# A change to a kernel

A Trainium2 kernel in raw Bass. Each change is traced through the code before it is run; then its result is given, and at the end why.

## The inputs

From the reference program:

~~~python
kernel_name = 'mk_adj_ffn_d2_adj_r2_0c82df'
~~~

The reference program's inputs, by name, type and shape:

~~~text
x: float32 [8, 1024, 128]
adj: int32 [8, 1024, 1024]
L0_gnn_W: float32 [256, 128]
L0_gnn_b: float32 [128]
L0_ffn_Wg: float32 [128, 8]
L0_ffn_bg: float32 [8]
L0_ffn_W1: float32 [8, 128, 512]
L0_ffn_b1: float32 [8, 512]
L0_ffn_W2: float32 [8, 512, 128]
L0_ffn_b2: float32 [8, 128]
L1_gnn_Wq: float32 [128, 128]
L1_gnn_Wk: float32 [128, 128]
L1_gnn_Wv: float32 [128, 128]
L1_gnn_Wo: float32 [128, 128]
L1_gnn_bo: float32 [128]
L1_ffn_router_w1: float32 [128, 64]
L1_ffn_router_b1: float32 [64]
L1_ffn_router_w2: float32 [64, 6]
L1_ffn_router_b2: float32 [6]
L1_ffn_expert_w1: float32 [6, 128, 128]
L1_ffn_expert_b1: float32 [6, 128]
L1_ffn_expert_w2: float32 [6, 128, 128]
L1_ffn_expert_b2: float32 [6, 128]
L1_ffn_expert_w3: float32 [6, 128, 128]
L1_ffn_expert_b3: float32 [6, 128]
~~~

## The kernel

This version passes the check below. Parts that the changes do not touch are left out, as marked.

~~~python
from contextlib import ExitStack
import concourse.bass as bass
from concourse import mybir
F32 = mybir.dt.float32
BF16 = mybir.dt.bfloat16
F16 = mybir.dt.float16
U8 = mybir.dt.uint8
I32 = mybir.dt.int32
U32 = mybir.dt.uint32
ALU = mybir.AluOpType
ACT = mybir.ActivationFunctionType
AX = mybir.AxisListType
GRAPHS, NODES, C = 8, 1024, 128
P = 128
TILES = NODES // P
HALF = 512
HTILES = HALF // P
SLOTS = 25
TOP = 32
ROUNDS = TOP // 8
ROWS = NODES + 1
E0, HID0 = 8, 512
HC = HID0 // P
E1, RH = 6, 64
EP = 8
HEADS, D = 8, 16
PARTS = 3
PAIRS = 6
QPART = [0, 1, 0, 1, 2, 0]
KPART = [0, 0, 1, 1, 0, 2]
SROWS = PAIRS * D
GH = 4
BIG = float(2 ** 30)
LOWEST = -3.0e38
EPS = 1e-5
ORDER0 = [(hf, e) for hf in range(2) for e in range(E0)]
FINDS_EARLY = 20
ORDER1 = [(hf, e) for hf in range(2) for e in range(E1)]
UNITS_LATE = 2
def spread(main, extra):
    s, done = [], 0
    for n, step in enumerate(main):
        s.append(step)
        upto = (n + 1) * len(extra) // len(main)
        s += extra[done:upto]
        done = upto
    return s + extra[done:]
def schedule(att, unit, near, load):
    scores = []
    if att:
        for t in range(TILES):
            scores.append(("mask", t))
            if t + 1 < TILES:
                scores.append(("load_mask", t + 1))
            scores += [("s", t, h) for h in range(HEADS)]
    finds = []
    if near:
        for t in range(TILES):
            finds += [("find", t, 0), ("find", t, 1)]
            if t + 2 < TILES:
                finds.insert(len(finds) - 1, ("load_adj", t + 2))
            if t > 0:
                finds.append(("pmax", t - 1))
        finds.append(("pmax", TILES - 1))
    def experts0(mine):
        s = []
        for k in range(len(mine) + 1):
            if k < len(mine):
                s += [("up0", mine[k], c) for c in range(HC)]
            if k > 0:
                s += [("down0", mine[k - 1], tt) for tt in range(HTILES)] + [("acc0", mine[k - 1])]
        return s
    units = list(range(len(ORDER0))) if unit else []
    late = units[len(units) - UNITS_LATE:] if att and unit else []
    early = units[:len(units) - len(late)]
    groups = [(qh, g) for qh in range(2) for g in range(2)]
    second = []
    if att:
        second = [("mparts",), ("mT",)]
        for n, (qh, g) in enumerate(groups):
            for kc in range(TILES):
                second.append(("st", qh, g, kc))
                if kc == 1 and n > 0:
                    second.append(("fin", *groups[n - 1]))
                if kc == 3 and n == 2:
                    second.append(("proj", 0))
                if kc > 0:
                    second.append(("av", qh, g, kc - 1))
            second.append(("av", qh, g, TILES - 1))
        second += [("fin", 1, 1), ("proj", 1)]
    s = []
    main = spread(experts0(early), scores) if early else scores
    if not main:
        s += finds
    elif not second:
        s += spread(main, finds)
    else:
        cut = FINDS_EARLY if finds else 0
        s += spread(main, finds[:cut]) + second[:2]
        s += spread(second[2:], finds[cut:])
    u = [experts0([k]) for k in late] if late else []
    if att:
        s += [("x2",), ("lnv", 3)]
    s += u[0] if u else []
    if att:
        s += [("ln", 3), ("t1",)]
    s += sum(u[1:], [])
    chain = []
    if near:
        s += [("bias",)] if not unit else []
    if att:
        s += [("cha", 1)]
    if unit:
        s += [("take",)]
    if near:
        s += [("load_res",), ("gnn",)]
    if att:
        s += [("chb", 1)]
    if unit:
        s += [("lnv", 2), ("ln", 2)]
    if att:
        s += [("chc", 1)]
    if unit:
        chain += [("qT",)]
    if near:
        chain += [("gnn_add",), ("lnv", 1)]
    if unit:
        chain += [("qk", 0)]
    if near:
        chain += [("ln", 1)]
    if unit:
        chain += [("qk", 1)]
    if near:
        chain += [("t0",)]
    if unit:
        chain += [("v",)]
    if load:
        chain += [("load_x",)]
    if near:
        chain += [("cha", 0), ("chb", 0), ("chc", 0)]
    if load:
        chain += [("lnv", 0), ("ln", 0), ("store_x",), ("next_adj", 0), ("next_adj", 1)]
    if unit:
        chain += [("next_mask",)]
    experts1 = []
    if att:
        n1 = len(ORDER1)
        for k in range(n1 + 3):
            if k < n1:
                experts1.append(("u1", k))
            if 1 <= k <= n1:
                experts1.append(("u2", k - 1))
            if 2 <= k <= n1 + 1:
                experts1.append(("y1", k - 2))
            if k >= 3:
                experts1.append(("acc1", k - 3))
    s += spread(experts1, chain) if experts1 else chain
    if att:
        s.append(("store",))
    if load and not near:
        s.append(("load_w",))
    return s
def signals(step):
    k = step[0]
    H = lambda *key: [("H", key, 1)]
    Y = lambda *key: [("Y", key, 1)]
# ... lines 167 to 180 left out
    if k == "store_x":
        return [("tab", step, 16)]
    if k in ("load_adj", "next_adj"):
        return [(f"adj{step[1] % 2}", step, 16)]
    if k in ("load_mask", "next_mask"):
        return [("adjm", step, 16)]
    if k == "mask":
        return [("adjmf", step, 1)]
    if k == "find":
        return [("adjf", step, 1)] if step[2] == 0 else [("idx", step, 1)]
    if k == "pmax":
        return [(f"gat{step[1] % 2}", step, 16 * SLOTS), ("gf", step, 1), ("aggr", step, 1)]
    if k == "qT":
        return H("ta", 0) + H("ta", 1) + H("tq", 0) + H("tq", 1)
    if k == "qk":
        i = step[1]
        return (H("qk", i, 0) + H("qk", i, 1) + [("q1", ("q1", i, 0), 1), ("q1", ("q1", i, 1), 1),
                ("parts", step, 1), ("pd", step, 16), ("stack", step, 16 * PAIRS)])
    if k == "v":
        return H("v", 0) + H("v", 1)
    if k == "t0":
        return H("t0", 0) + H("t0", 1) + Y("lg0")
    if k == "t1":
        return H("t1", 0) + H("t1", 1) + H("r1", 0) + H("r1", 1) + Y("lg1")
    if k == "cha":
        return ([("dl", ("sm",), 1), ("ed", ("sm",), 1)] if step[1] == 1 else []) + [("dl", step, 1), ("ed", step, 1)]
    if k == "chb":
        return [("wts", step, 1)] + H("wT", step[1])
    if k == "chc":
        return H("b", step[1], 0) + H("b", step[1], 1)
    if k == "up0":
        return H(*step)
    if k == "down0":
        return Y("y0", step[1]) if step[2] == HTILES - 1 else []
    if k == "s":
        return [("A", step, 1)]
    if k == "mparts":
        return [("mp", step, 1)]
    if k == "mT":
        return Y("mT", 0) + Y("mT", 1) + [("ms", step, 16 * PARTS)]
    if k == "st":
        return [("A", (*step, pr), 1) for pr in range(2)]
    if k == "av":
        return Y("av", step[1], step[2]) if step[3] == TILES - 1 else []
    if k == "fin":
        return H("ctx", step[1], step[2])
    if k == "proj":
        return H("ctxT", step[1]) + H("proj", step[1])
    if k in ("u1", "u2"):
        return H(*step)
# ... lines 231 to 235 left out
BANKS = {"A": 2, "H": 2, "Y": 2}
class Pass:
    def __init__(self, before, att, unit, near, load):
        self.att, self.unit, self.near, self.load = att, unit, near, load
        self.steps = schedule(att, unit, near, load)
# ... lines 241 to 243 left out
        for step in self.steps:
# ... lines 245 to 257 left out
    def after(self, times):
        if times > 1:
            assert all((self.ring[n] - self.start["ring"].get(n, 0)) % BANKS[n] == 0 for n in self.ring)
        end = {n: self.start.get(n, 0) + times * c for n, c in self.count.items()}
        return {**self.start, **end, "ring": self.ring}
def graph_kernel(nc, x, adj, gW, gb, Wg, bg, W1, b1, W2, b2, Wq, Wk, Wv, Wo, bo,
                 rw1, rb1, rw2, rb2, ew1, eb1, ew2, eb2, ew3, eb3, out):
    ctx = ExitStack()
    with ctx:
        def sb(name, shape, dt=F32):
            return ctx.enter_context(nc.sbuf_tensor(name, shape, dt))
        def sem(name):
            return ctx.enter_context(nc.semaphore(name))
        table = nc.dram_tensor("table", (ROWS, C), F32, kind="Internal").ap()
        parts_dram = nc.dram_tensor("parts_dram", (2, PARTS, P, NODES), BF16, kind="Internal").ap()
# ... lines 273 to 299 left out
        keeps = [sb(f"keep{i}", [P, TILES]) for i in range(3)]
        G = sb("G", [P, 2, SLOTS, C])
# ... lines 302 to 305 left out
        XT = sb("XT", [P, NODES])
        XT2 = sb("XT2", [P, NODES])
        XB = sb("XB", [P, NODES])
# ... lines 309 to 324 left out
        wts = [sb(f"wts{i}", [P, P // EP, EP]) for i in range(2)]
        WT = sb("WT", [2 * TILES * EP, P])
# ... lines 327 to 329 left out
        HB = sb("HB", [P, 2, HC, HALF])
        adjm = sb("adjm", [P, NODES], I32)
        drop = sb("drop", [P, TILES])
        mask = sb("mask", [P, TILES, NODES], BF16)
        QS = sb("QS", [P, HEADS, NODES], BF16)
        KS = sb("KS", [P, HEADS, NODES], BF16)
        VS = sb("VS", [P, TILES, HEADS * (D + 1) + 32 - (D + 1)])
        VH = VS[:, :, 0:HEADS * (D + 1)].rearrange("p t (h e) -> p t h e", e=D + 1)
        parts = sb("parts", [P, PARTS, NODES], BF16)
        junk = parts[:, 0, :]
        MX = sb("MX", [P, HEADS, TILES])
# ... lines 341 to 346 left out
        XF = mask[:, 0:2, :].rearrange("p a n -> p (a n)").bitcast(F32)
        XQ = HB[:, 1, 0:2, :].rearrange("p a (t c) -> p (a t) c", c=C)
        rest = tmp
        CT = tmp
        ctxn = xn[:, 0:HTILES, :]
        ring_banks = {
            "A": [ctx.enter_context(nc.psum_tensor(f"PA{i}", [P, NODES], F32)) for i in range(2)],
            "H": [ctx.enter_context(nc.psum_tensor(f"PH{i}", [P, HALF], F32)) for i in range(2)],
            "Y": [ctx.enter_context(nc.psum_tensor(f"PY{i}", [P, HALF], F32)) for i in range(2)],
# ... lines 356 to 363 left out
        S = {name: sem(words) for name, words in {
# ... lines 365 to 383 left out
        def over_passes(eng, body):
            for g, ps in passes:
                if g == 0:
                    with eng.Fori(0, GRAPHS - 3) as b:
                        body(ps, b, b)
                else:
                    body(ps, 0, g)
        def reached(ps, turn, name, key=None):
            here = ps.place[name, key] if key is not None else 0
            return turn * ps.count.get(name, 0) + (ps.start.get(name, 0) + here)
        def at(ps, turn, name, key=None):
            return S[name], reached(ps, turn, name, key)
        def psum(ps, key):
            return ring_banks[ps.bank[key][0]][int(ps.bank[key][1])]
        def ring_place(ps, turn, key):
            name = ps.bank[key]
            return name, turn * ps.count[name] + (ps.start[name] + ps.place["bank", key])
        def is_free(ps, turn, key):
            name, v = ring_place(ps, turn, key)
            return free[name], v - 1
        def is_taken(ps, turn, key):
            name, v = ring_place(ps, turn, key)
            return free[name], v
        def is_full(ps, turn, key):
            name, v = ring_place(ps, turn, key)
            return full[name], v - 1
        def filled(ps, key):
            return full[ps.bank[key]], 1
        def emptied(ps, key):
            return free[ps.bank[key]], 1
# ... lines 414 to 419 left out
        block = ctx.enter_context(nc.Block())
        def held_by(eng, pad, pool=False):
            if pool:
                eng.tensor_tensor(pad[0:1, 0:1], pad[0:1, 1:2], pad[0:1, 2:3], ALU.add)
                eng.drain()
            else:
                eng.memset(pad[0:1, 0:1], 0.0)
# ... lines 427 to 446 left out
        N_LOADS = 16 * (len(loads) + len(late_loads))
        N_CONST = 6
        @block.sync
        def _(sp):
            sp.wait_ge(s_const, N_CONST)
            sp.dma_start(table[NODES:ROWS, :], zrows).then_inc(S["out"], 16)
            def body(ps, turn, b):
                for step in ps.steps:
                    kind = step[0]
                    if kind == "load_x":
                        if ps.near:
                            sp.wait_ge(*is_taken(ps, turn, ("xn", 1)))
                        sp.dma_start(xn0[:, :, :], x_v[b + 3, :, :, :]).then_inc(S["xin"], 16)
                    elif kind == "load_w":
                        for dst, src in loads + late_loads:
                            sp.dma_start(dst, src).then_inc(s_w, 16)
                    elif kind == "load_res":
                        if ps.unit:
                            sp.wait_ge(*at(ps, turn, "took", ("take",)))
                        sp.dma_start(res_n[:, :, :], x_v[b + 2, :, :, :]).then_inc(S["resx"], 16)
                    elif kind == "store_x":
                        sp.wait_ge(*at(ps, turn, "xn0", ("ln", 0)))
                        sp.dma_start(table[0:NODES, :].rearrange("(t p) c -> p t c", p=P),
                                     xn0[:, :, :]).then_inc(S["tab"], 16)
                    elif kind == "load_adj":
                        t = step[1]
                        sp.wait_ge(*at(ps, turn, "adjf", ("find", t - 2, 0)))
                        sp.dma_start(adj_sb[:, t % 2, :], adj_v[b + 2, t, :, :]).then_inc(S[f"adj{t % 2}"], 16)
                    elif kind == "next_adj":
                        t = step[1]
                        if ps.near:
                            sp.wait_ge(*at(ps, turn, "adjf", ("find", TILES - 1, 0)))
                        sp.dma_start(adj_sb[:, t, :], adj_v[b + 3, t, :, :]).then_inc(S[f"adj{t}"], 16)
                    elif kind == "load_mask":
                        t = step[1]
                        sp.wait_ge(*at(ps, turn, "adjmf", ("mask", t - 1)))
                        sp.dma_start(adjm[:, :], adj_v[b, t, :, :]).then_inc(S["adjm"], 16)
                    elif kind == "next_mask":
                        if ps.att:
                            sp.wait_ge(*at(ps, turn, "adjmf", ("mask", TILES - 1)))
                        sp.dma_start(adjm[:, :], adj_v[b + 1, 0, :, :]).then_inc(S["adjm"], 16)
                    elif kind == "qk":
                        i = step[1]
                        sp.wait_ge(*at(ps, turn, "parts", step))
                        sp.dma_start(parts_dram[i, :, :, :].rearrange("k p n -> p k n"),
                                     parts[:, :, :]).then_inc(S["pd"], 16)
                        sp.wait_ge(*at(ps, turn, "pd", step))
                        stack, which = ((QS, QPART), (KS, KPART))[i]
                        for j, k in enumerate(which):
                            sp.dma_start(stack[D * j:D * j + D, :, :],
                                         parts_v[i, k, :, :, :]).then_inc(S["stack"], 16)
                    elif kind == "mT":
                        sp.wait_ge(*is_taken(ps, turn, ("mT", 1)))
                        for k in range(PARTS):
                            sp.dma_start(QS[SROWS + k:SROWS + k + 1, :, :].rearrange("o h n -> o (h n)"),
                                         mT[0:HEADS * TILES, k, :]).then_inc(S["ms"], 16)
                    elif kind == "store":
                        sp.wait_ge(*is_taken(ps, turn, ("y1", len(ORDER1) - 1)))
                        sp.dma_start(out_v[b, :, :, :], res_f).then_inc(S["out"], 16)
            over_passes(sp, body)
            sp.wait_ge(S["out"], 16 * GRAPHS + 16)
        @block.gpsimd
        def _(pool):
            pool.memset(ident[:, :], 0.0).then_inc(s_ident, 1)
            pool.memset(identb[:, :], 0.0).then_inc(s_ident, 1)
            pool.memset(pool_pad[:, :], 0.0).then_inc(s_ident, 1)
            pool.memset(tmp[:, 0:2 * P], 0.0).then_inc(s_const, 1)
            pool.memset(bias_diag[:, :, :], 0.0).then_inc(s_const, 1)
            pool.iota(countdown[:, :], pattern=[[-1, NODES]], base=NODES, channel_multiplier=0,
                      allow_small_or_imprecise_dtypes=True).then_inc(s_const, 1)
            pool.iota(eidx[:, :, :], pattern=[[0, TILES], [1, EP]], base=0, channel_multiplier=0,
                      allow_small_or_imprecise_dtypes=True).then_inc(s_const, 1)
            pool.wait_ge(s_ident, 3)
            for m in (ident, identb):
                pool.affine_select(out=m[:, :], in_=m[:, :], compare_op=ALU.not_equal, fill=1.0,
                                   base=0, pattern=[[-1, P]], channel_multiplier=1).then_inc(s_const, 1)
            pool.wait_ge(s_const, N_CONST)
            pool.wait_ge(S["out"], 16)
            def body(ps, turn, b):
                if ps.near:
                    pool.wait_ge(*at(ps, turn, "tab"))
                    for t in range(TILES):
                        pool.wait_ge(*at(ps, turn, "idx", ("find", t, 1)))
                        held_by(pool, pool_pad, True)
                        if t >= 2:
                            pool.wait_ge(*at(ps, turn, "gf", ("pmax", t - 2)))
                            held_by(pool, pool_pad, True)
                        for s in range(SLOTS):
                            pool.indirect_dma_start(
                                G[:, t % 2, s, :], None, table,
                                bass.IndirectOffsetOnAxis(slot_idx[:, t, s:s + 1], axis=0),
                                bounds_check=ROWS - 1, oob_is_err=False).then_inc(S[f"gat{t % 2}"], 16)
            over_passes(pool, body)
        @block.vector
        def _(dve):
            def settle(ins):
                dve.drain()
                return ins
            def moments(ps, turn, i):
                if i == 0:
                    dve.wait_ge(*at(ps, turn, "xin", ("load_x",)))
                src = (xn0, res_n, res_b, res_b)[i]
                for t in range(TILES):
                    dve.bn_stats(st[:, t, :], src[:, t, :])
                dve.drain()
                for t in range(TILES):
                    dve.bn_aggr(mv[:, t, :], st[:, t, :])
                dve.drain()
                settle(dve.tensor_scalar(sd[:, :], mv[:, :, 1], EPS, None, ALU.add).then_inc(S["var"], 1))
            def norm(ps, turn, step):
                i = step[1]
                src, dst = ((xn0, xn0), (res_n, xn), (res_b, xn), (res_b, xn))[i]
                if i == 1 and ps.unit:
                    dve.wait_ge(*is_taken(ps, turn, ("tq", 1)))
                    held_by(dve, dve_pad)
                if i == 2 and ps.att:
                    dve.wait_ge(*is_taken(ps, turn, ("t1", 1)))
                    held_by(dve, dve_pad)
                dve.wait_ge(*at(ps, turn, "sq", step))
                settle(dve.reciprocal(rstd[:, :], sq[:, :]))
                for t in range(TILES):
                    ins = dve.tensor_scalar(dst[:, t, :], src[:, t, :], mv[:, t, 0:1], rstd[:, t:t + 1],
                                            ALU.subtract, ALU.mult)
                if i == 2:
                    dve.drain()
                    for t in range(TILES):
                        ins = dve.tensor_scalar(XQ[:, t, :], xn[:, t, :], keeps[1][:, t:t + 1], None, ALU.mult)
                ins.then_inc(S["xn0" if i == 0 else "xn"], 1)
                dve.drain()
            def find(ps, turn, t, part):
                tp = top[:, t % 2, :]
                if part == 0:
                    dve.wait_ge(*at(ps, turn, f"adj{t % 2}", ("load_adj", t) if t >= 2 else None))
                    settle(dve.scalar_tensor_tensor(out=score[:, :], in0=adj_sb[:, t % 2, :], scalar=0,
                                                    in1=countdown[:, :], op0=ALU.not_equal,
                                                    op1=ALU.mult).then_inc(S["adjf"], 1))
                for r in (range(0, 2) if part == 0 else range(2, ROUNDS)):
                    settle(dve.max(tp[:, 8 * r:8 * r + 8], score[:, :]))
                    if r < ROUNDS - 1:
                        settle(dve.match_replace(score[:, :], tp[:, 8 * r:8 * r + 8], score[:, :], 0.0))
                if part == 1:
                    dve.tensor_scalar(slot_idx[:, t, :], tp[:, 0:SLOTS], -1.0, float(NODES),
                                      ALU.mult, ALU.add).then_inc(S["idx"], 1)
                    dve.tensor_scalar(keeps[2][:, t:t + 1], tp[:, 0:1], 0.0, None, ALU.is_gt)
                    settle(dve.tensor_scalar(floor[:, t:t + 1], tp[:, SLOTS:SLOTS + 1], 0.0, LOWEST,
                                             ALU.is_gt, ALU.mult))
            def pool_max(ps, turn, t):
                dve.wait_ge(*at(ps, turn, f"gat{t % 2}", ("pmax", t)))
                settle(dve.tensor_reduce(out=agg[:, t, :], in_=G[:, t % 2, :, :].rearrange("p s c -> p c s"),
                                         axis=AX.X, op=ALU.max).then_inc(S["gf"], 1))
                settle(dve.tensor_scalar(agg[:, t, :], agg[:, t, :], floor[:, t:t + 1], None,
                                         ALU.max).then_inc(S["aggr"], 1))
            def gnn_add(ps, turn):
                dve.wait_ge(*at(ps, turn, "resx", ("load_res",)))
# ... lines 601 to 614 left out
            def two_best(ps, turn, step):
                layer = step[1]
                if layer == 0:
                    dve.wait_ge(*is_full(ps, turn, ("lg0",)))
                    ins = dve.tensor_tensor(lg[:, :, 0:E0],
                                            psum(ps, ("lg0",))[:, 0:TILES * E0].rearrange("p (t e) -> p t e", e=E0),
                                            bg_b[:, :].unsqueeze(1).to_broadcast([P, TILES, E0]), ALU.add)
                    ins.then_inc(*emptied(ps, ("lg0",)))
                    dve.drain()
                    values = lg
                else:
                    dve.wait_ge(*is_full(ps, turn, ("lg1",)))
                    ins = dve.tensor_tensor(lg[:, :, 0:E1],
                                            psum(ps, ("lg1",))[:, 0:TILES * E1].rearrange("p (t e) -> p t e", e=E1),
                                            rb2_b[:, :].unsqueeze(1).to_broadcast([P, TILES, E1]), ALU.add)
                    ins.then_inc(*emptied(ps, ("lg1",)))
                    dve.drain()
                    settle(dve.tensor_reduce(out=dlt[:, :], in_=lg[:, :, 0:E1], axis=AX.X, op=ALU.max))
# ... lines 633 to 653 left out
            def weigh(ps, turn, step):
                layer = step[1]
                dve.wait_ge(*at(ps, turn, "ed", ("cha", layer)))
                settle(dve.tensor_scalar(w1st[:, :], ed[:, :], 1.0, None, ALU.add))
                settle(dve.reciprocal(w1st[:, :], w1st[:, :]))
                settle(dve.tensor_tensor(w2nd[:, :], ed[:, :], w1st[:, :], ALU.mult))
                for i, w in enumerate((w1st, w2nd)):
                    dve.tensor_tensor(pick[:, i, :, :], pick[:, i, :, :],
                                      w[:, :].unsqueeze(2).to_broadcast([P, TILES, EP]), ALU.mult)
                dve.drain()
                settle(dve.tensor_tensor(wts[layer][:, layer * TILES:(layer + 1) * TILES, :], pick[:, 0, :, :], pick[:, 1, :, :],
                                         ALU.add).then_inc(S["wts"], 1))
            def add_biases(ps, turn, step):
                layer = step[1]
                key = ("wT", layer)
                dve.wait_ge(*is_full(ps, turn, key))
                mine = slice(layer * TILES * EP, (layer + 1) * TILES * EP)
                dve.tensor_copy(WT[mine, :], psum(ps, key)[mine, 0:P]).then_inc(*emptied(ps, key))
                dve.drain()
                res = (res_n, res_f)[layer]
                for hf in range(2):
                    key = ("b", layer, hf)
                    dve.wait_ge(*is_full(ps, turn, key))
                    ins = dve.tensor_tensor(res[:, htiles[hf], :], res[:, htiles[hf], :],
                                            psum(ps, key)[:, :].rearrange("p (t c) -> p t c", c=C), ALU.add)
                    ins.then_inc(*emptied(ps, key))
                dve.drain()
            def combine(ps, turn, layer, i):
                hf, e = (ORDER0, ORDER1)[layer][i]
                res = (res_n, res_f)[layer]
                key = (f"y{layer}", i)
                dve.wait_ge(*is_full(ps, turn, key))
                for tt in range(HTILES):
                    t = hf * HTILES + tt
                    ins = dve.scalar_tensor_tensor(out=res[:, t, :], in0=psum(ps, key)[:, tt * C:(tt + 1) * C],
                                                   scalar=wts[layer][:, layer * TILES + t, e:e + 1], in1=res[:, t, :],
                                                   op0=ALU.mult, op1=ALU.add)
                ins.then_inc(*emptied(ps, key))
                dve.drain()
# ... lines 693 to 710 left out
            dve.memset(KS[SROWS:SROWS + PARTS, :, :], 1.0)
            dve.memset(mparts[:, :, :], 0.0)
            dve.memset(lg[:, :, :], -1.0)
            dve.memset(pr_sb[:, :, :], -1.0)
            for w in wts:
                dve.memset(w[:, :, :], 0.0)
            for k in keeps:
                dve.memset(k[:, :], 0.0)
            dve.drain()
            dve.memset(VH[:, :, :, D:D + 1], 1.0)
            dve.drain()
            def body(ps, turn, b):
                for i in range(2):
                    settle(dve.tensor_copy(keeps[i][:, :], keeps[i + 1][:, :]))
                settle(dve.tensor_scalar(drop[:, :], keeps[0][:, :], -BIG, None, ALU.mult))
                for step in ps.steps:
                    kind = step[0]
                    if kind == "lnv":
                        moments(ps, turn, step[1])
                    elif kind == "ln":
                        norm(ps, turn, step)
                    elif kind == "bias":
                        dve.wait_ge(s_btp, 1)
                        settle(dve.tensor_copy(bias_T[:, :], ring_banks["Y"][0][:, 0:P]).then_inc(s_bt, 1))
                    elif kind == "find":
                        find(ps, turn, step[1], step[2])
                    elif kind == "pmax":
                        pool_max(ps, turn, step[1])
                    elif kind == "gnn_add":
                        gnn_add(ps, turn)
                    elif kind == "cha":
                        two_best(ps, turn, step)
                    elif kind == "chb":
                        weigh(ps, turn, step)
                    elif kind == "chc":
                        add_biases(ps, turn, step)
                    elif kind == "acc0":
                        combine(ps, turn, 0, step[1])
                    elif kind == "acc1":
                        combine(ps, turn, 1, step[1])
                    elif kind == "x2":
                        settle(dve.tensor_copy(res_f, res_b[:, :, :]))
                    elif kind == "take":
                        settle(dve.tensor_copy(res_b[:, :, :], res_n[:, :, :]).then_inc(S["took"], 1))
                    elif kind == "qk":
                        split_parts(ps, turn, step[1])
                    elif kind == "mask":
                        t = step[1]
                        if t == TILES // 2:
                            dve.wait_ge(*at(ps, turn, "out"))
                            held_by(dve, dve_pad)
                        dve.wait_ge(*at(ps, turn, "adjm", ("load_mask", t) if t >= 1 else None))
                        settle(dve.tensor_scalar(mask[:, t, :], adjm[:, :], 0, drop[:, t:t + 1],
                                                 ALU.is_le, ALU.mult).then_inc(S["adjmf"], 1))
                    elif kind == "s":
                        _, t, h = step
# ... lines 767 to 822 left out
        def _(act):
            def copy_out(dst, ps, turn, key):
                act.wait_ge(*is_full(ps, turn, key))
                act.activation(dst, psum(ps, key)[:, :], ACT.Copy).then_inc(*emptied(ps, key))
            def body(ps, turn, b):
                for step in ps.steps:
                    kind = step[0]
                    if kind == "lnv":
                        act.wait_ge(*at(ps, turn, "var", ("ln", step[1])))
                        act.activation(sq[:, :], sd[:, :], ACT.Sqrt).then_inc(S["sq"], 1)
                    elif kind == "gnn":
# ... lines 834 to 866 left out
                    elif kind == "up0":
# ... lines 868 to 870 left out
                        act.activation(HB[:, i % 2, c, :], psum(ps, step)[:, :], ACT.Gelu,
                                               bias=bias_T[:, e * HC + c:e * HC + c + 1]).then_inc(*emptied(ps, step))
                    elif kind == "st":
                        _, qh, g, kc = step
# ... lines 875 to 882 left out
                    elif kind == "t1":
                        for hf in range(2):
                            copy_out(XF[:, half[hf]], ps, turn, ("t1", hf))
                        for hf in range(2):
                            key = ("r1", hf)
                            act.wait_ge(*is_full(ps, turn, key))
                            act.activation(XT2[0:RH, half[hf]], psum(ps, key)[0:RH, :], ACT.Relu,
                                                   bias=bias_T[0:RH, RB1:RB1 + 1]).then_inc(*emptied(ps, key))
                    elif kind in ("u1", "u2"):
                        j = step[1]
# ... lines 893 to 895 left out
                        act.activation(HB[:, 0, k + j % 2, :], psum(ps, step)[:, :], ACT.Relu,
                                               bias=bias_T[:, col + e:col + e + 1]).then_inc(*emptied(ps, step))
            over_passes(act, body)
        @block.tensor
        def _(pe):
            def transposes(ps, turn, key, src, hf):
                pe.wait_ge(*is_free(ps, turn, key))
                for tt in range(HTILES):
                    ins = pe.transpose(psum(ps, key)[:, tt * P:(tt + 1) * P], src[:, hf * HTILES + tt, :], ident[:, :])
                ins.then_inc(*filled(ps, key))
            def rows_times(ps, turn, key, srcT, hf, weight):
                pe.wait_ge(*is_free(ps, turn, key))
                for tt in range(HTILES):
                    t = hf * HTILES + tt
                    ins = pe.matmul(psum(ps, key)[:, tt * C:(tt + 1) * C], srcT[:, t * P:(t + 1) * P], weight,
                                    start=True, stop=True)
                ins.then_inc(*filled(ps, key))
            def body(ps, turn, b):
                for step in ps.steps:
# ... lines 915 to 920 left out
                    elif kind == "gnn":
                        pe.wait_ge(*at(ps, turn, "xn0"))
                        pe.wait_ge(*at(ps, turn, "aggr", ("pmax", TILES - 1)))
                        for hf in range(2):
                            transposes(ps, turn, ("xn", hf), xn0, hf)
# ... lines 926 to 936 left out
                    elif kind == "qT":
                        pe.wait_ge(*at(ps, turn, "xn", ("ln", 2)))
                        for hf in range(2):
                            transposes(ps, turn, ("ta", hf), xn, hf)
# ... lines 941 to 955 left out
                    elif kind == "t0":
                        pe.wait_ge(*at(ps, turn, "xn", ("ln", 1)))
                        for hf in range(2):
                            transposes(ps, turn, ("t0", hf), xn, hf)
                        pe.wait_ge(*is_taken(ps, turn, ("t0", 0)))
                        pe.wait_ge(*is_taken(ps, turn, ("t0", 1)))
                        pe.wait_ge(*is_free(ps, turn, ("lg0",)))
                        for t in range(TILES):
                            ins = pe.matmul(psum(ps, ("lg0",))[:, t * E0:(t + 1) * E0], XT[:, t * P:(t + 1) * P],
                                            Wg_sb[:, :], start=True, stop=True)
                        ins.then_inc(*filled(ps, ("lg0",)))
                    elif kind == "chb":
                        layer = step[1]
                        pe.wait_ge(*at(ps, turn, "wts", step))
                        key = ("wT", layer)
                        pe.wait_ge(*is_free(ps, turn, key))
                        pe.transpose(psum(ps, key)[:, 0:P], wts[layer][:, :, :].rearrange("p t e -> p (t e)"),
                                     ident[:, :]).then_inc(*filled(ps, key))
                    elif kind == "chc":
                        layer = step[1]
                        pe.wait_ge(*is_taken(ps, turn, ("wT", layer)))
                        for hf in range(2):
                            key = ("b", layer, hf)
                            pe.wait_ge(*is_free(ps, turn, key))
                            first_row = (2 * layer + hf) * HTILES * EP
                            rows = slice(first_row, first_row + HTILES * EP)
                            pe.matmul(psum(ps, key)[:, :], WT[rows, :],
                                      bias_diag[rows, :, :].rearrange("k t c -> k (t c)"),
                                      start=True, stop=True).then_inc(*filled(ps, key))
                    elif kind == "up0":
                        _, i, c = step
                        hf, e = ORDER0[i]
                        pe.wait_ge(*is_free(ps, turn, step))
                        pe.matmul(psum(ps, step)[:, :], W1_sb[:, e, c * P:(c + 1) * P], XT[:, half[hf]],
                                         start=True, stop=True).then_inc(*filled(ps, step))
                    elif kind == "down0":
                        _, i, tt = step
                        hf, e = ORDER0[i]
                        key = ("y0", i)
                        if tt == 0:
                            for c in (HC - 2, HC - 1):
                                pe.wait_ge(*is_taken(ps, turn, ("up0", i, c)))
                            pe.wait_ge(*is_free(ps, turn, key))
                        for c in range(HC):
                            ins = pe.matmul(psum(ps, key)[:, tt * C:(tt + 1) * C],
                                            HB[:, i % 2, c, tt * P:(tt + 1) * P], W2_sb[:, e, c, :],
                                            start=(c == 0), stop=(c == HC - 1))
                        if tt == HTILES - 1:
# ... lines 1004 to 1067 left out
                    elif kind == "t1":
                        pe.wait_ge(*at(ps, turn, "xn", ("ln", 3)))
                        for hf in range(2):
                            transposes(ps, turn, ("t1", hf), xn, hf)
                        for hf in range(2):
                            pe.wait_ge(*is_taken(ps, turn, ("t1", hf)))
                            key = ("r1", hf)
                            pe.wait_ge(*is_free(ps, turn, key))
                            pe.matmul(psum(ps, key)[0:RH, :], rw1_sb[:, :], XF[:, half[hf]],
                                             start=True, stop=True).then_inc(*filled(ps, key))
                        pe.wait_ge(*is_taken(ps, turn, ("r1", 0)))
                        pe.wait_ge(*is_taken(ps, turn, ("r1", 1)))
                        pe.wait_ge(*is_free(ps, turn, ("lg1",)))
                        for t in range(TILES):
                            ins = pe.matmul(psum(ps, ("lg1",))[:, t * E1:(t + 1) * E1], XT2[0:RH, t * P:(t + 1) * P],
                                            rw2_sb[:, :], start=True, stop=True)
                        ins.then_inc(*filled(ps, ("lg1",)))
                    elif kind == "u1":
                        hf, e = ORDER1[step[1]]
# ... lines 1087 to 1107 left out
_INS = ['x', 'adj', 'L0_gnn_W', 'L0_gnn_b', 'L0_ffn_Wg', 'L0_ffn_bg', 'L0_ffn_W1', 'L0_ffn_b1', 'L0_ffn_W2',
# ... lines 1109 to 1111 left out
def kernel(**inputs):
# ... lines 1113 to 1117 left out
    for name in _INS:
        a = np.ascontiguousarray(inputs[name])
        arrays[f"in_{name}"] = a
        args.append(nc.dram_tensor(f"in_{name}", a.shape, mybir.dt.from_np(a.dtype), kind="ExternalInput").ap())
    out = nc.dram_tensor("out_x", (GRAPHS, NODES, C), F32, kind="ExternalOutput").ap()
# ... lines 1123 to 1126 left out
~~~

## The check

Each version is built for the chip and then run in the instruction-level simulator with its race detector on. The run must end, and the outputs must be finite and agree with the reference within bounds. A version can fail by a data race, a semaphore race, a deadlock, NaN or inf, wrong values, a read of memory that it has not written, or a refusal by the build. The simulator fills memory that was never written with NaN and refuses most reads of bytes that still belong to an earlier tile. The race detector takes semaphore waits and drains, with what follows from them, as order. Queue order serves between TensorE's matmuls and transposes, except in the row-tile case below; on another engine it does not order a compute instruction's write after an earlier compute instruction's read, whatever the distance. It also counts as data races, when nothing orders them, two engines on one PSUM bank and 32-partition quadrant, reads included; two matmuls from different row tiles of one tiling mode into one bank and quadrant; and two Pool instructions in which different Q7 cores both read or both write the same 16 partitions, the cores being counted from each operand's start partition. A wait on an engine's compute instruction covers its earlier compute instructions. Most reads of SBUF or PSUM bytes last written under another tensor's name are refused, padding included.

## Change 1, to the kernel above

~~~diff
--- before.py
+++ after.py
@@ -34,9 +34,10 @@
 LOWEST = -3.0e38
 EPS = 1e-5
 ORDER0 = [(hf, e) for hf in range(2) for e in range(E0)]
-FINDS_EARLY = 20
+FINDS_EARLY = 12
 ORDER1 = [(hf, e) for hf in range(2) for e in range(E1)]
-UNITS_LATE = 2
+AHEAD = 2
+UNITS_LATE = 4
 def spread(main, extra):
     s, done = [], 0
     for n, step in enumerate(main):
@@ -55,13 +56,12 @@
             scores += [("s", t, h) for h in range(HEADS)]
     finds = []
     if near:
-        for t in range(TILES):
+        for t in range(AHEAD, TILES):
             finds += [("find", t, 0), ("find", t, 1)]
             if t + 2 < TILES:
                 finds.insert(len(finds) - 1, ("load_adj", t + 2))
-            if t > 0:
-                finds.append(("pmax", t - 1))
-        finds.append(("pmax", TILES - 1))
+            finds.append(("pmax", t - AHEAD))
+        finds += [("pmax", t) for t in range(TILES - AHEAD, TILES - 1)]
     def experts0(mine):
         s = []
         for k in range(len(mine) + 1):
@@ -87,8 +87,7 @@
                 if kc > 0:
                     second.append(("av", qh, g, kc - 1))
             second.append(("av", qh, g, TILES - 1))
-        second += [("fin", 1, 1), ("proj", 1)]
-    s = []
+    s = [("load_adj", t) for t in range(AHEAD, AHEAD + 2)] if near else []
     main = spread(experts0(early), scores) if early else scores
     if not main:
         s += finds
@@ -98,28 +97,39 @@
         cut = FINDS_EARLY if finds else 0
         s += spread(main, finds[:cut]) + second[:2]
         s += spread(second[2:], finds[cut:])
-    u = [experts0([k]) for k in late] if late else []
+    late_up = [[("up0", k, c) for c in range(HC)] for k in late] + [[]] * 5
+    late_down = [[("down0", k, tt) for tt in range(HTILES)] for k in late] + [[]] * 5
+    late_acc = [[("acc0", k)] for k in late] + [[]] * 5
     if att:
-        s += [("x2",), ("lnv", 3)]
-    s += u[0] if u else []
+        s += [("fin", 1, 1)] + late_up[0] + [("proj", 1), ("x2",), ("lnv", 3)]
+    if near:
+        s += [("pmax", TILES - 1)]
+    s += late_down[0] + late_up[1]
     if att:
-        s += [("ln", 3), ("t1",)]
-    s += sum(u[1:], [])
-    chain = []
+        s += [("ln", 3)]
+    s += late_acc[0]
+    if att:
+        s += [("t1",)]
+    s += late_down[1]
+    for n in range(2, len(late)):
+        s += late_up[n] + late_acc[n - 1] + late_down[n]
     if near:
-        s += [("bias",)] if not unit else []
+        s += ([("bias",)] if not unit else [])
     if att:
         s += [("cha", 1)]
+    s += late_acc[max(1, len(late) - 1)]
     if unit:
-        s += [("take",)]
+        s += [("take",), ("lnv", 2)]
     if near:
         s += [("load_res",), ("gnn",)]
     if att:
         s += [("chb", 1)]
     if unit:
-        s += [("lnv", 2), ("ln", 2)]
+        s += [("ln", 2)]
     if att:
         s += [("chc", 1)]
+    s += [("shift",)]
+    chain = []
     if unit:
         chain += [("qT",)]
     if near:
@@ -132,16 +142,20 @@
         chain += [("qk", 1)]
     if near:
         chain += [("t0",)]
+    if load:
+        chain += [("next_adj", 0), ("next_adj", 1)]
     if unit:
-        chain += [("v",)]
+        chain += [("v",), ("next_mask",)]
     if load:
-        chain += [("load_x",)]
+        chain += [("load_x",), ("find", 0, 0)]
     if near:
-        chain += [("cha", 0), ("chb", 0), ("chc", 0)]
+        chain += [("cha", 0)]
     if load:
-        chain += [("lnv", 0), ("ln", 0), ("store_x",), ("next_adj", 0), ("next_adj", 1)]
-    if unit:
-        chain += [("next_mask",)]
+        chain += [("find", 0, 1)]
+    if near:
+        chain += [("chb", 0), ("chc", 0)]
+    if load:
+        chain += [("lnv", 0), ("ln", 0), ("store_x",), ("find", 1, 0), ("find", 1, 1)]
     experts1 = []
     if att:
         n1 = len(ORDER1)
@@ -470,12 +484,12 @@
                                      xn0[:, :, :]).then_inc(S["tab"], 16)
                     elif kind == "load_adj":
                         t = step[1]
-                        sp.wait_ge(*at(ps, turn, "adjf", ("find", t - 2, 0)))
+                        sp.wait_ge(*at(ps, turn, "adjf", ("find", t - 2, 0) if t - 2 >= AHEAD else None))
                         sp.dma_start(adj_sb[:, t % 2, :], adj_v[b + 2, t, :, :]).then_inc(S[f"adj{t % 2}"], 16)
                     elif kind == "next_adj":
                         t = step[1]
                         if ps.near:
-                            sp.wait_ge(*at(ps, turn, "adjf", ("find", TILES - 1, 0)))
+                            sp.wait_ge(*at(ps, turn, "adjf", ("find", TILES - 2 + t, 0)))
                         sp.dma_start(adj_sb[:, t, :], adj_v[b + 3, t, :, :]).then_inc(S[f"adj{t}"], 16)
                     elif kind == "load_mask":
                         t = step[1]
@@ -526,7 +540,7 @@
                 if ps.near:
                     pool.wait_ge(*at(ps, turn, "tab"))
                     for t in range(TILES):
-                        pool.wait_ge(*at(ps, turn, "idx", ("find", t, 1)))
+                        pool.wait_ge(*at(ps, turn, "idx", ("find", t, 1) if t >= AHEAD else None))
                         held_by(pool, pool_pad, True)
                         if t >= 2:
                             pool.wait_ge(*at(ps, turn, "gf", ("pmax", t - 2)))
@@ -576,7 +590,7 @@
             def find(ps, turn, t, part):
                 tp = top[:, t % 2, :]
                 if part == 0:
-                    dve.wait_ge(*at(ps, turn, f"adj{t % 2}", ("load_adj", t) if t >= 2 else None))
+                    dve.wait_ge(*at(ps, turn, f"adj{t % 2}", ("load_adj" if t >= AHEAD else "next_adj", t)))
                     settle(dve.scalar_tensor_tensor(out=score[:, :], in0=adj_sb[:, t % 2, :], scalar=0,
                                                     in1=countdown[:, :], op0=ALU.not_equal,
                                                     op1=ALU.mult).then_inc(S["adjf"], 1))
@@ -720,9 +734,6 @@
             dve.memset(VH[:, :, :, D:D + 1], 1.0)
             dve.drain()
             def body(ps, turn, b):
-                for i in range(2):
-                    settle(dve.tensor_copy(keeps[i][:, :], keeps[i + 1][:, :]))
-                settle(dve.tensor_scalar(drop[:, :], keeps[0][:, :], -BIG, None, ALU.mult))
                 for step in ps.steps:
                     kind = step[0]
                     if kind == "lnv":
@@ -748,6 +759,10 @@
                         combine(ps, turn, 0, step[1])
                     elif kind == "acc1":
                         combine(ps, turn, 1, step[1])
+                    elif kind == "shift":
+                        for i in range(2):
+                            settle(dve.tensor_copy(keeps[i][:, :], keeps[i + 1][:, :]))
+                        settle(dve.tensor_scalar(drop[:, :], keeps[0][:, :], -BIG, None, ALU.mult))
                     elif kind == "x2":
                         settle(dve.tensor_copy(res_f, res_b[:, :, :]))
                     elif kind == "take":
~~~

### Trace

1. Hunks in diff order.
 - Constants: `FINDS_EARLY` 20→12, `UNITS_LATE` 2→4, new `AHEAD = 2`.
 - `finds`: tiles 2..7 only; `pmax` lags by two; `pmax 7` leaves the list.
 - `second` loses `("fin", 1, 1), ("proj", 1)`; `s` starts with `load_adj` 2 and 3 when `near`.
 - Tail: late expert units split into `late_up` (H ring), `late_down` (Y ring) and `late_acc`, woven around `ln 3`, `t1` (H, Y) and `cha 1`; new step `shift`.
 - Chain: `next_adj`, `next_mask` earlier; `find 0` and `find 1` in passes with `load`.
 - SP waits for `load_adj`, `next_adj` (`adjf`); Pool wait on `idx`; DVE wait in `find` (`adj0`, `adj1`).
 - DVE: the shift of `keeps` and `drop` moves from the body's start to `shift`.

2. `adj_sb` slots and `adjf`. Does any load overwrite a tile still being read? In a full pass the DVE increments `adjf` at finds 2..7, then 0, 1.
 - `load_adj 2` and `3` wait for the pass's start value, which covers the previous pass's finds 0 and 1.
 - `load_adj 4` (slot 0) waits for `("find", 2, 0)`; `load_adj 7` (slot 1) waits for `("find", 5, 0)`.
 - `next_adj 0` waits for find 6, the last reader of slot 0, and `next_adj 1` for find 7, the last of slot 1.
 - In a pass with `load` alone there is no earlier reader.
 The line `("find", TILES - 2 + t, 0)` keeps reader before writer in each slot.

3. Waits on `adj0`/`adj1`. `find 0` uses `("next_adj", 0)`, which `signals` registers for the same pass, since both steps sit under `load`. Each slot's loads are issued one after the other, each behind a find that waited for the one before, so no two increments of one count are in flight together.

4. `slot_idx`, `floor`, `top`. `find 0` of graph b+3 writes `slot_idx[:, 0, :]` in pass b. Could a gather of graph b+2 still read it? `pool_max` waits for `gat0` at `("pmax", 0)` earlier on the DVE, and all eight `pmax` steps precede the chain. The Trainium skill's page on DMA says the full increment is what means a transfer has landed, and the wait asks for the full `16 * SLOTS` per tile. `floor` is read by the DVE only, behind drains. Pool's wait for tiles 0 and 1 is the pass's start value of `idx`, which covers the previous pass's two finds.

5. `keeps` and `drop`. Before `shift` in pass b the holdings are keeps[0] = graph b, keeps[1] = b+1, keeps[2] = b+2. `ln 2` reads `keeps[1]` for graph b+1 before `shift`, and `mask` reads `drop` for graph b before it. The finds of graph b+3 write columns 0 and 1 of `keeps[2]` after `shift`. First use: the load-only pass fills columns 0 and 1 for graph 0, the next pass fills the rest and shifts, so the numbers line up. `gnn_add` and `split_parts` are partly left out; whether they read `keeps` is not shown.

6. The tail, for a full pass. `late` holds four units, called L0..L3. By the new lines the order is:
 `fin 1 1`, up L0, `proj 1`, `x2`, `lnv 3`, `pmax 7`, down L0, up L1, `ln 3`, acc L0, `t1`, down L1; then n = 2: up L2, acc L1, down L2; n = 3: up L3, acc L2, down L3; then `cha 1`, then `late_acc[max(1, 3)]` = acc L3.
 All engines walk this one list. The down steps are PE steps; the acc steps and `cha` are DVE steps.

7. Y ring through this stretch. `signals` gives `Y("y0", i)` at the last `down0` of a unit and `Y("lg1")` in `t1`. `up0`, `fin` and `proj` use H. `x2`, `lnv`, `ln` and `acc0` are DVE or ACT work: the printed PE lines show no bank for them, though part of `signals` is left out. With `BANKS["Y"] = 2` and banks dealt in turn, calling L0's bank a:

 | user | bank | emptied by |
 |---|---|---|
 | y0 L0 | a | acc L0 |
 | lg1 | b | `cha 1` |
 | y0 L1 | a | acc L1 |
 | y0 L2 | b | acc L2 |
 | y0 L3 | a | acc L3 |

 The dealing in turn is in a left-out line of `__init__`, but `after` asserts `(self.ring[n] - ...) % BANKS[n] == 0`, which fits a running counter modulo the bank count.

8. Question: can PE enter down L2? At `tt == 0` it executes `pe.wait_ge(*is_free(ps, turn, key))`, which asks that every earlier user of bank b was emptied, `lg1` included. The printed release of `lg1` is `ins.then_inc(*emptied(ps, ("lg1",)))` in `two_best`, called for `kind == "cha"`. So down L2 needs the DVE to reach `cha 1`.

9. Question: can the DVE reach `cha 1` first? After acc L0 its next late steps are acc L1 and acc L2, both ahead of `cha 1`.
 - acc L1 waits for y0 L1 in bank a, freed by acc L0; PE fills it, so acc L1 passes.
 - acc L2 runs `combine`, whose wait is `dve.wait_ge(*is_full(ps, turn, key))` for y0 L2. Only PE's down L2 raises it.
 The DVE stops at acc L2 for PE, and PE stops at down L2 for `cha 1`, which lies behind acc L2 on the DVE. That is a closed cycle that no timing can avoid.

10. Comparison with other counts, as a test of the arithmetic. With two late units, as before, the users are L0 (a), lg1 (b), L1 (a): nothing needs bank b before `cha 1`. With three under the new lines, acc L2 would be the `late_acc[max(1, 2)]` after `cha 1`: the DVE would free `lg1`, then PE could run down L2. Only the fourth late unit places acc L2 before `cha 1`.

11. Which pass meets it? `late` is filled only where `att and unit`. The prologue passes, without `att`, have no `lg1` and, where `unit` is set, give all sixteen units to `early`. The first pass with both flags is the loop's first turn, and it blocks there.

12. Other new neighbours, briefly. The H ring in the tail: up L0 and up L1 are emptied by ACT in list order, and ACT waits there only for PE to fill them. `proj 1` after up L0 keeps the same order on all engines. `HB[:, i % 2, ...]` alternates by unit; up L2 reuses L0's half, and acc L0 has passed by then, so down L0 was complete.

13. Weighing. The adjacency, index and `keeps` moves hold on the printed lines. The fault met first, and certain, is the PE/DVE cycle over the Y bank that holds `lg1`: down L2 waits for `cha 1`, and acc L2, ahead of `cha 1`, waits for down L2. The forecast is a hang in the first pass that has both `att` and `unit`. The remaining doubt is the unseen bank-dealing line.

Verdict before the run: it deadlocks (chance of passing: 4 in 100).

### Result

The version deadlocked.

~~~text
DeadlockException: Deadlock detected!
simulate(): machine quiescent with 46 timeline(s) still parked — deadlock:
  core 0 I-11531: parked on SemWait { wait: SyncWait { sync_type: semaphore, id: 111, ant_name: Some("psum_Y1_free"), wait_mode: sem_ge_reg, wait_value: None, wait_reg: Some("PE_tmp_11497") }, receive_overhead_ns: 29 }
  core 0 I-16918: parked on SemWait { wait: SyncWait { sync_type: semaphore, id: 123, ant_name: Some("residual_taken"), wait_mode: sem_ge_reg, wait_value: None, wait_reg: Some("SP_tmp_168") }, receive_overhead_ns: 0 }
  core 0 I-16928: parked on SemWait { wait: SyncWait { sync_type: semaphore, id: 125, ant_name: Some("table_stored"), wait_mode: sem_ge_reg, wait_value: None, wait_reg: Some("Pool_tmp_1795") }, receive_overhead_ns: 8 }
[cut]
~~~

## Trying a fix

Steps 8 and 9: `I-11531` on `PE_tmp_11497`, semaphore 111 `psum_Y1_free`, is PE awaiting the `lg1` bank. `cha 1` must precede down L2. Likely the same slip, if `y1` uses Y: `lg0` awaits `cha 0`, now later than a blocked `acc1`.

~~~diff
--- before.py
+++ after.py
@@ -112,10 +112,10 @@
         s += [("t1",)]
     s += late_down[1]
+    if att:
+        s += [("cha", 1)]
     for n in range(2, len(late)):
         s += late_up[n] + late_acc[n - 1] + late_down[n]
     if near:
         s += ([("bias",)] if not unit else [])
-    if att:
-        s += [("cha", 1)]
     s += late_acc[max(1, len(late) - 1)]
     if unit:
@@ -146,11 +146,11 @@
         chain += [("next_adj", 0), ("next_adj", 1)]
     if unit:
-        chain += [("v",), ("next_mask",)]
-    if load:
-        chain += [("load_x",), ("find", 0, 0)]
+        chain += [("v",)]
     if near:
         chain += [("cha", 0)]
+    if unit:
+        chain += [("next_mask",)]
     if load:
-        chain += [("find", 0, 1)]
+        chain += [("load_x",), ("find", 0, 0), ("find", 0, 1)]
     if near:
         chain += [("chb", 0), ("chc", 0)]
~~~

`cha 1` now empties `lg1` before acc L1 and acc L2. In a full pass `t0` follows expert step 16, so `y1 4` needs `lg0`'s bank; `cha 0` moves from after step 31 to 24, before `acc1 4` at 26. Without `load` it moves from 40 to 36, before `acc1 7` at 38. Four late units and early finds stay. Left-out readers of `keeps` and `score` remain the main risk; a pass is likelier than not. Chance of passing: 77 in 100.

The patched version passed the check.

The pass bears out the `lg1` cycle and its cure; the program was not run on a chip. That `cha 1` must precede down L2 holds for the order in time; in the step list it is enough that `cha 1` stands before acc L2, as step 10 of the trace shows for three late units. The second hunk, moving `cha 0`, was not tested alone: it guesses at the left-out `y1` lines of `signals`, so whether `lg0` would have blocked is not proven. Its counts hold on the printed `spread`. Four late units stay; given up is placing `("find", 0, 0)` ahead of `cha 0` and splitting the find around it.

## Why change 1 failed

A bank is emptied only by its reader's step, so that step must precede, on the reader's engine, any step that waits for a later user of the same bank. The rule comes from the code's own semaphore waits: `is_free` on PE and `is_full` on the DVE. Before the change, two late units left no later user of that bank ahead of `cha 1`. Engines synchronise only through semaphores, as the Trainium skill's architecture page states, so a chip would hang too.

The trace in hindsight. Steps 7 to 9 decided it: the bank table, PE's wait for `lg1`'s bank, and the DVE's wait ahead of `cha 1`. Step 7 rested on the left-out bank dealing in `__init__`, marked as such; the result supports it. The trace did not carry the same bank list on to `lg0`, `cha 0` and the `y1` units of the chain. Step 6 says that all engines walk the one list, which is false of Pool: its body loops over the tiles and never reads `ps.steps`. The cycle is between PE and the DVE, so this does not change the verdict. Step 5 left open whether `gnn_add` and `split_parts` read `keeps`; the patched version keeps the moved `shift`, so the move does no harm under this check, whether or not they read it.

To carry over. When more work units are placed between the filling and the emptying of a bank in a ring, list the ring's users in order. Then check that the engine that empties the bank does not, ahead of that step, wait for the bank's next fill or for anything that the filling engine does after that fill.
